# Regrouping the PSUM banks of the two attention score passes (two for the first, three for the second), with the ring counts, the row-maximum transfer and the split of the next input moved to suit

A Trainium2 kernel in raw Bass, reviewed for correctness before it was run.

## The reference

~~~python
import numpy as np
import jax
import jax.numpy as jnp
def _softmax(x, axis=-1):
    return jax.nn.softmax(x, axis=axis)
def _gelu(x):
    return jax.nn.gelu(x, approximate=True)
def _silu(x):
    return jax.nn.silu(x)
def _sigmoid(x):
    return jax.nn.sigmoid(x)
def _layernorm(x, axis=-1, eps=1e-05):
    m = jnp.mean(x, axis=axis, keepdims=True)
    v = jnp.var(x, axis=axis, keepdims=True)
    return (x - m) / jnp.sqrt(v + eps)
def _scatter_add(tgt, idx, src, axis=0):
    return tgt.at[idx].add(src)
def _segment_sum(src, seg, n):
    return jax.ops.segment_sum(src, seg, n)
kernel_name = 'mk_seq_postln_d1_jaxref_r8_7b13cb'
def setup_inputs(seed: int=0):
    np.random.seed(seed)
    _w = jnp.asarray
    def _L0_attn_setup():
        import jax, jax.numpy as jnp
        import numpy as np
        B, S, HID = (1, 256, 512)
        NH, NKV = (32, 8)
        HD = HID // NH
        GROUPS = NH // NKV
        ROPE_THETA = 10000.0
        def _rope_cos_sin(seq_len, head_dim, dtype=jnp.float32):
            inv_freq = 1.0 / ROPE_THETA ** (jnp.arange(0, head_dim, 2, dtype=jnp.float32) / head_dim)
            t = jnp.arange(seq_len, dtype=jnp.float32)
            freqs = jnp.outer(t, inv_freq)
            emb = jnp.concatenate([freqs, freqs], axis=-1)
            return (jnp.cos(emb).astype(dtype), jnp.sin(emb).astype(dtype))
        def _rotate_half(x):
            x1, x2 = jnp.split(x, 2, axis=-1)
            return jnp.concatenate([-x2, x1], axis=-1)
        def _apply_rope(x, cos, sin):
            return x * cos[None, None] + _rotate_half(x) * sin[None, None]
        key = jax.random.key(seed)
        k1, k2, k3, k4, k5 = jax.random.split(key, 5)
        return {'hidden_states': jax.random.normal(k1, (B, S, HID), jnp.float32), 'Wq': jax.random.normal(k2, (NH * HD, HID), jnp.float32) * 0.02, 'Wk': jax.random.normal(k3, (NKV * HD, HID), jnp.float32) * 0.02, 'Wv': jax.random.normal(k4, (NKV * HD, HID), jnp.float32) * 0.02, 'Wo': jax.random.normal(k5, (HID, NH * HD), jnp.float32) * 0.02}
    _L0_attn_in = _L0_attn_setup()
    def _L0_ffn_setup():
        import jax, jax.numpy as jnp
        import numpy as np
        HID, INTER = (512, 1792)
        B, S = (2, 256)
        def _binary_diff_weight(w, base):
            d = w - base
            coeff = jnp.mean(jnp.abs(d))
            return base + coeff * jnp.sign(d)
        key = jax.random.key(seed)
        ks = jax.random.split(key, 7)
        return {'hidden_states': jax.random.normal(ks[0], (B, S, HID), dtype=jnp.float32), 'w1': jax.random.normal(ks[1], (INTER, HID), dtype=jnp.float32) * 0.02, 'mean_w1': jax.random.normal(ks[2], (INTER, HID), dtype=jnp.float32) * 0.02, 'w2': jax.random.normal(ks[3], (HID, INTER), dtype=jnp.float32) * 0.02, 'mean_w2': jax.random.normal(ks[4], (HID, INTER), dtype=jnp.float32) * 0.02, 'w3': jax.random.normal(ks[5], (INTER, HID), dtype=jnp.float32) * 0.02, 'mean_w3': jax.random.normal(ks[6], (INTER, HID), dtype=jnp.float32) * 0.02}
    _L0_ffn_in = _L0_ffn_setup()
    _d = {'L0_attn_hidden_states': _L0_attn_in['hidden_states'], 'L0_attn_Wq': _L0_attn_in['Wq'], 'L0_attn_Wk': _L0_attn_in['Wk'], 'L0_attn_Wv': _L0_attn_in['Wv'], 'L0_attn_Wo': _L0_attn_in['Wo'], 'L0_ffn_w1': _L0_ffn_in['w1'], 'L0_ffn_mean_w1': _L0_ffn_in['mean_w1'], 'L0_ffn_w2': _L0_ffn_in['w2'], 'L0_ffn_mean_w2': _L0_ffn_in['mean_w2'], 'L0_ffn_w3': _L0_ffn_in['w3'], 'L0_ffn_mean_w3': _L0_ffn_in['mean_w3']}
    _x0 = _d['L0_attn_hidden_states']
    _d['L0_attn_hidden_states'] = jax.random.normal(jax.random.fold_in(jax.random.key(seed), 1), (4, 512, 512), dtype=_x0.dtype)
    del _x0
    return _d
def reference(L0_attn_hidden_states, L0_attn_Wq, L0_attn_Wk, L0_attn_Wv, L0_attn_Wo, L0_ffn_w1, L0_ffn_mean_w1, L0_ffn_w2, L0_ffn_mean_w2, L0_ffn_w3, L0_ffn_mean_w3):
    def _L0_attn_ref(hidden_states, Wq, Wk, Wv, Wo):
        import jax, jax.numpy as jnp
        import numpy as np
        B, S, HID = (1, 256, 512)
        NH, NKV = (32, 8)
        HD = HID // NH
        GROUPS = NH // NKV
        ROPE_THETA = 10000.0
        def _rope_cos_sin(seq_len, head_dim, dtype=jnp.float32):
            inv_freq = 1.0 / ROPE_THETA ** (jnp.arange(0, head_dim, 2, dtype=jnp.float32) / head_dim)
            t = jnp.arange(seq_len, dtype=jnp.float32)
            freqs = jnp.outer(t, inv_freq)
            emb = jnp.concatenate([freqs, freqs], axis=-1)
            return (jnp.cos(emb).astype(dtype), jnp.sin(emb).astype(dtype))
        def _rotate_half(x):
            x1, x2 = jnp.split(x, 2, axis=-1)
            return jnp.concatenate([-x2, x1], axis=-1)
        def _apply_rope(x, cos, sin):
            return x * cos[None, None] + _rotate_half(x) * sin[None, None]
        bsz, q_len, _ = hidden_states.shape
        q = (hidden_states @ Wq.T).reshape(bsz, q_len, NH, HD).transpose(0, 2, 1, 3)
        k = (hidden_states @ Wk.T).reshape(bsz, q_len, NKV, HD).transpose(0, 2, 1, 3)
        v = (hidden_states @ Wv.T).reshape(bsz, q_len, NKV, HD).transpose(0, 2, 1, 3)
        cos, sin = _rope_cos_sin(q_len, HD, hidden_states.dtype)
        q = _apply_rope(q, cos, sin)
        k = _apply_rope(k, cos, sin)
        k = jnp.repeat(k, GROUPS, axis=1)
        v = jnp.repeat(v, GROUPS, axis=1)
        scale = 1.0 / jnp.sqrt(jnp.asarray(HD, hidden_states.dtype))
        logits = jnp.einsum('bhqd,bhkd->bhqk', q, k) * scale
        causal = jnp.tril(jnp.ones((q_len, q_len), dtype=bool))
        logits = jnp.where(causal[None, None], logits, jnp.finfo(logits.dtype).min)
        attn = jax.nn.softmax(logits, axis=-1)
        out = jnp.einsum('bhqk,bhkd->bhqd', attn, v)
        out = out.transpose(0, 2, 1, 3).reshape(bsz, q_len, NH * HD)
        return out @ Wo.T
    def _L0_ffn_ref(hidden_states, w1, mean_w1, w2, mean_w2, w3, mean_w3):
        import jax, jax.numpy as jnp
        import numpy as np
        HID, INTER = (512, 1792)
        B, S = (2, 256)
        def _binary_diff_weight(w, base):
            d = w - base
            coeff = jnp.mean(jnp.abs(d))
            return base + coeff * jnp.sign(d)
        W1 = _binary_diff_weight(w1, mean_w1)
        W2 = _binary_diff_weight(w2, mean_w2)
        W3 = _binary_diff_weight(w3, mean_w3)
        gate = jnp.einsum('bsh,ih->bsi', hidden_states, W1)
        up = jnp.einsum('bsh,ih->bsi', hidden_states, W3)
        h = jax.nn.silu(gate) * up
        return jnp.einsum('bsi,hi->bsh', h, W2)
    x = L0_attn_hidden_states
    x = _layernorm(x + _L0_attn_ref(x, L0_attn_Wq, L0_attn_Wk, L0_attn_Wv, L0_attn_Wo), axis=-1)
    x = _layernorm(x + _L0_ffn_ref(x, L0_ffn_w1, L0_ffn_mean_w1, L0_ffn_w2, L0_ffn_mean_w2, L0_ffn_w3, L0_ffn_mean_w3), axis=-1)
    return x
_drawn_inputs = setup_inputs
def setup_inputs(seed=0):
    import zlib
    import numpy as np
    out = dict(_drawn_inputs(seed))
    spreads = {}
    factors = {'L0_attn_Wq': 8.0, 'L0_attn_Wk': 8.0}
    for name, (base, spread) in spreads.items():
        noise = np.random.default_rng([zlib.crc32(name.encode()), seed]).standard_normal(out[name].shape)
        drawn = base * np.exp(spread * noise) if base else spread * noise
        out[name] = jnp.asarray(drawn.astype(out[name].dtype))
    for name, factor in factors.items():
        out[name] = (out[name] * factor).astype(out[name].dtype)
    return out
~~~

## The kernel before

This version passed the check below.

Parts that the change does not touch are left out, as marked.

~~~python
from contextlib import ExitStack
import numpy as np
import concourse.bass as bass
from concourse import mybir
F32 = mybir.dt.float32
F32R = mybir.dt.float32r
BF16 = mybir.dt.bfloat16
ALU = mybir.AluOpType
ACT = mybir.ActivationFunctionType
AX_X = mybir.AxisListType.X
P = 128
B, S, D = 4, 512, 512
NH, NKV, HD = 32, 8, 16
GH = NH // NKV
F = 1792
KT = D // P
QT = S // P
NT = F // P
SCALE = float(HD) ** -0.5
EPS = 1e-5
MASKED = -3.0e38
ROWS = 6 * HD
Q_PARTS = (0, 0, 1, 1, 0, 2)
K_PARTS = (0, 1, 0, 1, 2, 0)
U1 = [(0, 0, 4), (1, 0, 2), (1, 2, 2)] + [(t, h, 1) for t in (2, 3) for h in range(GH)]
U2 = [(t, h, 1) for t in (0, 1) for h in range(GH)] + [(2, 0, 2), (2, 2, 2), (3, 0, 4)]
NU = len(U1)
LAST2 = [max(n for n, u in enumerate(U2) if u[0] == t) for t in range(QT)]
LAG = 2
NCO = NT
V_TILE, K_TILE = 5, 4
PROJECT = {0: (V_TILE, "cur"), 1: (2, "cur"), 2: (3, "cur"), 4: (0, "nxt"), 5: (K_TILE, "nxt"), 6: (1, "nxt")}
PROJECT_AT = (3, 5, 7, 8)
TURN = {1: 0, 3: 1}
ROPES = {1: 3, 2: 4, 4: 5, 5: 6, 6: 7}
SPLIT_X = {(2, 10): (0, 1), (3, 9): (2,), (3, 10): (3,)}
FIRST = ((K_TILE, 0), (0, 1), (1, 2))
N_ROPE = 5
OUT_STEP = 4
def uses(prev, cur, nxt):
    have, order = {"prev": prev, "cur": cur, "nxt": nxt}, []
    for st in range(NKV):
# ... lines 43 to 53 left out
class Section:
    def __init__(self, b, prev, cur, nxt):
        self.b, self.prev, self.cur, self.nxt = b, prev, cur, nxt
        self.uses = uses(prev, cur, nxt)
# ... lines 58 to 66 left out
    def use(self, what, st):
        n = self.uses.get((what, st))
        return None if n is None else (self.g0 + n, (self.parity + n) % 2)
    def behind(self, st, lag):
        g = st - lag
        if g >= 0:
            return (self.b * NKV + g, g) if self.cur else None
        return (self.b * NKV + g, g + NKV) if self.prev else None
    def tile(self, st, lag):
        g = self.behind(st, lag)
        if g is None or g[1] % 2 == 0:
            return None
        d = st - lag
        j = (d - 1) // 2
        return (self.b * KT + j, j % KT, self.b + j // KT)
def split_tile(sec, st):
    k = {0: 0, 1: 1, 3: 2, 4: 3}.get(st)
    return None if k is None or not sec.prev else ((sec.b - 1) * KT + k, k)
class Run:
    def __init__(self, eng, section):
        self.eng, self.section = eng, section
BANKS_P1, BANK_P2, BANK_O, BANK_G = (0, 1, 5), 2, 4, 6
def hold(eng, semaphore, value, passed):
    eng.wait_ge(semaphore, value)
    if not isinstance(value, int):
        eng.sem_inc(passed, 1)
def layer(nc, xt, x, wqkv, wo, wall, cos, sin, ident, identf, mask, out):
    with ExitStack() as top:
        def sem(name):
            return top.enter_context(nc.semaphore(name))
# ... lines 97 to 160 left out
        stored = sem("stored")
        passed = sem("passed")
        PS = top.enter_context(nc.psum_tensor("PS", [P, 8, 512], F32))
        y = top.enter_context(nc.sbuf_tensor("y", [P, B * QT, D], F32))
        idf = top.enter_context(nc.sbuf_tensor("idf", [P, P], F32))
        asum = top.enter_context(nc.sbuf_tensor("asum", [P, 3, NCO], F32))
        few = top.enter_context(nc.sbuf_tensor("few", [P, 6, QT], F32))
        csum, coef, sd, mean, shift, rs = (few[:, n] for n in range(6))
        onesf = top.enter_context(nc.sbuf_tensor("onesf", [P, P], F32))
        bnst = top.enter_context(nc.sbuf_tensor("bnst", [P, QT, 6], F32))
        mv = top.enter_context(nc.sbuf_tensor("mv", [P, QT, 2], F32))
        BANK_Y = 4
        PAIRS = NT // 2
        UNITS = 2 * B
        def turn_bank(n):
            return n % 2 if n >= (B - 1) * KT else BANKS_P1[n % 3]
        TURN_X1 = (3, 4, 6, 7, 9, 10)
        FIRST_PAIR = (0, 1, 2, B, B - 1, B + 1, B + 2, B + 3)
        o_dram = nc.dram_tensor("o_dram", (KT, 2 * GH, 2 * HD, S), F32, kind="Internal").ap()
        inv_dram = nc.dram_tensor("inv_dram", (KT, 2 * GH, S), F32, kind="Internal").ap()
        k_dram = nc.dram_tensor("k_dram", (3, HD, NKV, S), BF16, kind="Internal").ap()
        with ExitStack() as ctx:
            def sb(name, shape, dt):
                return ctx.enter_context(nc.sbuf_tensor(name, shape, dt))
            NC = NH * HD + 2 * NKV * HD
            NM = 3 * GH * QT
# ... lines 187 to 190 left out
            Oc = sb("Oc", [P, KT, S], F32)
            den, inv = sb("den", [P, 2 * GH * S // P], F32), sb("inv", [P, 2 * GH * S // P], F32)
            Inv = sb("Inv", [P, S], F32)
            OH, OL = sb("OH", [P, KT, S], F32R), sb("OL", [P, KT, S], F32R)
# ... lines 195 to 198 left out
            with ExitStack() as first:
                def sb1(name, shape, dt):
                    return first.enter_context(nc.sbuf_tensor(name, shape, dt))
# ... lines 202 to 212 left out
                V = sb1("V", [P, QT, NKV, 2 * HD], F32)
            XH, XL = sb("XH", [P, KT, B, S], F32R), sb("XL", [P, KT, B, S], F32R)
# ... lines 215 to 234 left out
            with nc.Block() as block:
                @block.sync
                def _(sp):
# ... lines 238 to 283 left out
                    def section(sec):
                        b = sec.b
                        for st in range(NKV):
                            if not sec.cur and st == 0:
                                sp.wait_ge(p2_done, (B * NKV - 2) * NU)
                                load(0, 0)
                            if sec.nxt and st < NCO // 2:
                                load_co(b, 2 * st)
                                load_co(b, 2 * st + 1)
                            if sec.nxt and st == 1:
                                load_xt(b + 1, 0)
                                load_xt(b + 1, 1)
                            if st == 2 and sec.cur and sec.prev:
                                hold(sp, p2_done, b * NKV * NU, passed)
                                stack_k(b, 1)
                            ps = st - 1 if st else 7
                            r = ROPES.get(ps)
                            tile, who = PROJECT.get(ps, (None, "cur"))
                            mine = r is not None and sec.has(who)
                            if mine and ps in (4, 5, 6):
                                last = {4: 1, 5: 3, 6: 3}[ps]
                                hold(sp, p2_done, (b * NKV + last + 1) * NU, passed)
                            if mine and ps in (1, 2) and sec.prev:
                                last = {1: 5, 2: 7}[ps]
                                hold(sp, p2_done, (b * NKV + last + 1 - NKV) * NU, passed)
                            if mine:
                                stacks(tile, b + (who == "nxt"), r + b * N_ROPE, 0)
                            if sec.nxt and st == 3:
                                load_xt(b + 1, 2)
                                load_xt(b + 1, 3)
                            m = sec.use("max", st)
                            if m:
                                hold(sp, g_free, m[0] + 3, passed)
                                h = GH * sec.behind(st, 1)[1]
                                sp.dma_start(Qs[ROWS:ROWS + 3, h:h + GH, :], mT[:]).then_inc(max_in, 16)
                            t = sec.tile(st, 4)
                            if t:
                                hold(sp, den_inv, t[0] + 1, passed)
                                sp.dma_start(inv_dram[t[1]], inv[:]).then_inc(inv_kept, 16)
                            g = sec.behind(st, 3)
                            if g:
                                hold(sp, o_out, g[0] + 2, passed)
                                sp.dma_start(o_dram[g[1] // 2, GH * (g[1] % 2):GH * (g[1] % 2) + GH], Oe[:]
                                             ).then_inc(o_kept, 16)
                            if mine:
                                stacks(tile, b + (who == "nxt"), r + b * N_ROPE, 1)
                            t = sec.tile(st, 3)
                            if t:
                                hold(sp, o_kept, t[0] * 32 + 48, passed)
                                hold(sp, o_split, t[0] + 1, passed)
                                sp.dma_start(Oc[:, t[1], :], o_dram[t[1], :, 0:HD, :]).then_inc(o_in[t[1]], 16)
                                sp.dma_start(den[:], o_dram[t[1], :, HD, :].rearrange("h (c x) -> h c x", x=den.shape[1])
# ... lines 336 to 341 left out
                            t = sec.tile(st, 4)
# ... lines 343 to 366 left out
                def _(pool):
                    def weight_diff(it, par):
                        pool.wait_ge(w_in[par], (it + 1) * 48)
                        for t in range(3):
                            w = Wr[par][:, t]
                            pool.tensor_tensor(w[:, 0], w[:, 0], w[:, 1], ALU.subtract).then_inc(w_diff, 1)
                    def split_max(g):
                        m = negM[:, g[1] % 2]
                        hold(pool, max_in, g[0] * 16 + 16, passed)
                        hold(pool, p1_free, g[0] * NU + NU + 3, passed)
                        pool.tensor_copy(mp[:, 0], m).then_inc(max_part, 1)
                        pool.wait_ge(max_part, g[0] * 3 + 1)
                        pool.tensor_tensor(m, m, mp[:, 0], ALU.subtract).then_inc(max_part, 1)
                        hold(pool, max_part, g[0] * 3 + 2, passed)
                        pool.tensor_copy(mp[:, 1], m).then_inc(max_part, 1)
                        pool.wait_ge(max_part, g[0] * 3 + 3)
                        pool.tensor_tensor(mp[:, 2], m, mp[:, 1], ALU.subtract).then_inc(max_split, 1)
                    def rope_add(r, n):
                        pool.wait_ge(g_free, n + 3)
                        pool.tensor_tensor(rp[:, 0], rp[:, 0], rp[:, 1], ALU.add).then_inc(added, 1)
                    def remainder(r):
                        pool.wait_ge(hi_out, r + 1)
                        pool.tensor_tensor(rp[:, 1], rp[:, 0], parts[:, 0], ALU.subtract).then_inc(rest, 1)
                    def low(r):
                        pool.wait_ge(mid_out, r + 1)
                        pool.tensor_tensor(parts[:, 2], rp[:, 1], parts[:, 1], ALU.subtract).then_inc(lo_out, 1)
                    def split_x(b, k):
                        pool.wait_ge(xhigh, b * KT + k + 1)
                        pool.tensor_tensor(xL[:, k], xraw[:, k % 2], xH[:, k].bitcast(F32), ALU.subtract
# ... lines 396 to 400 left out
                    def section(sec):
                        b = sec.b
                        for st in range(NKV):
                            ps = st - 1 if st else 7
                            mine = ps in ROPES and sec.has(PROJECT[ps][1])
                            r = ROPES.get(ps, 0) + b * N_ROPE
                            if sec.behind(st, 1):
                                split_max(sec.behind(st, 1))
                            if mine:
                                rope_add(r, sec.use("project", ps)[0])
                            if mine:
                                remainder(r)
                            if sec.nxt and st < NCO // 2:
                                diff(b, 2 * st)
                            t = sec.tile(st, 5)
                            if t:
                                pool.wait_ge(o_in[t[1]], t[2] * 16 + 16)
                                pool.wait_ge(inv_in, t[0] * 16 + 16)
                                o = Oc[:, t[1], :]
                                pool.tensor_tensor(o, o, Inv[:], ALU.mult).then_inc(o_norm, 1)
                            if mine:
                                low(r)
                            if sec.nxt and st < NCO // 2:
                                diff(b, 2 * st + 1)
                            t = split_tile(sec, st)
                            if t:
                                pool.wait_ge(o_high, t[0] + 1)
                                pool.tensor_tensor(OL[:, t[1]], Oc[:, t[1]], OH[:, t[1]].bitcast(F32), ALU.subtract
                                                   ).then_inc(o_split, 1)
                            if sec.nxt and st in (2, 3):
                                split_x(b + 1, 2 * st - 4)
                                split_x(b + 1, 2 * st - 3)
                            if not sec.cur and st in (0, 4):
                                weight_diff(0, st // 4)
                        if sec.prev:
                            pool.wait_ge(std_out, b)
                            pool.tensor_tensor(shift[:], mean[:], rs[:], ALU.mult).then_inc(shift_out, 1)
                    for k in range(KT):
                        split_x(0, k)
                    sections(Run(pool, section))
                    with pool.Fori(1, PAIRS) as it:
                        weight_diff(it, 0)
                        weight_diff(it, 1)
                    for b in range(B):
                        pool.wait_ge(std2_out, b + 1)
                        pool.tensor_tensor(shift[:], mean[:], rs[:], ALU.mult).then_inc(shift2_out, 1)
                @block.scalar
                def _(act):
# ... lines 449 to 451 left out
                    def sigmoid(n, par):
                        act.wait_ge(gu_done, n * 2 + 1)
                        act.wait_ge(h_out, n + 1)
                        act.activation(sg[:, par], PS[:, 2 * par, :], ACT.Sigmoid).then_inc(sig_out, 1)
                    def std(b):
                        act.wait_ge(var2_out, b + 1)
# ... lines 458 to 476 left out
                    def turned_high(n):
                        act.wait_ge(t_done, n + 1)
                        act.activation(XH[:, n % KT, n // KT, :], PS[:, turn_bank(n), :], ACT.Copy).then_inc(t_high, 1)
                    def begin_ffn():
                        sigmoid(0, 0)
# ... lines 482 to 488 left out
                    def exp_unit(g, n):
                        t, h, m = U2[n]
                        w = S - P * t
                        act.wait_ge(p2_done, g[0] * NU + n + 1)
                        if h == 0:
                            act.wait_ge(pv_done, g[0] * QT + t + 1)
                        act.activation(Pt[:, t % 2, h:h + m, P * t:S],
                                       PS[:, BANK_P2 + (g[1] * NU + n) % 2, 0:m * w].rearrange("p (m w) -> p m w", m=m),
                                       ACT.Exp, scale=SCALE).then_inc(exped, 1)
                    def o_copy(g):
                        act.wait_ge(pv_done, g[0] * QT + QT + 2)
                        act.wait_ge(o_kept, g[0] * 16 + 16)
                        act.activation(Oe[:], PS[:, BANK_O, :], ACT.Copy).then_inc(o_out, 1)
                    def abs_sum(b, c):
                        act.wait_ge(co_diff, b * NCO + c + 1)
                        act.activation(co[:, c % 2, 1], co[:, c % 2, 0], ACT.Abs,
                                       accum_out=asum[:, b, c:c + 1]).then_inc(co_abs, 1)
                    def section(sec):
                        b = sec.b
                        for st in range(NKV):
                            ps = st - 1 if st else 7
                            mine = ps in ROPES and sec.has(PROJECT[ps][1])
                            r = ROPES.get(ps, 0) + b * N_ROPE
                            g = sec.behind(st, LAG)
                            for n in range(NU):
                                if g:
# ... lines 515 to 536 left out
                                if n == 6:
                                    t = split_tile(sec, st)
                                    if t:
                                        act.wait_ge(o_norm, t[0] + 2)
                                        act.activation(OH[:, t[1]], Oc[:, t[1]], ACT.Copy).then_inc(o_high, 1)
                            if not sec.cur and st == 3:
# ... lines 543 to 565 left out
                def _(dve):
# ... lines 567 to 581 left out
                    def silu(n, par):
# ... lines 583 to 589 left out
                        dve.wait_ge(fchain, a)
                        dve.tensor_tensor(hL[:, par], hf[:], hH[:, par].bitcast(F32), ALU.subtract).then_inc(h_out, 1)
                    def accumulate(n, b):
                        for t in range(QT):
                            yt = y[:, b * QT + t, :]
                            dve.wait_ge(y_done, n * QT + t + 1)
                            dve.wait_ge(y_free, n * QT + t + 1)
                            dve.tensor_tensor(yt, PS[:, BANK_Y + t, :], yt, ALU.add).then_inc(y_free, 1)
                    def norm(n, b):
                        for t in range(QT):
# ... lines 600 to 611 left out
                        if b == B - 1:
                            dve.wait_ge(std2_out, b + 1)
                            for t in (2, 3):
                                yt = y[:, b * QT + t, :]
                                dve.tensor_scalar(yt, yt, mv[:, t, 0:1], rs[:, t:t + 1], ALU.subtract,
                                                  ALU.mult).then_inc(normed_late, 1)
                    def pair(it, first, last):
                        if not first:
# ... lines 620 to 639 left out
                    FCH_PAIR = 3 * UNITS + 2 * 6
                    FCH_START = 1 + 2 * 3 + 3 + FCH_PAIR
                    def turned_low(n):
                        dve.wait_ge(t_high, n + 1)
                        dve.tensor_tensor(XL[:, n % KT, n // KT, :], PS[:, turn_bank(n), :],
                                          XH[:, n % KT, n // KT, :].bitcast(F32), ALU.subtract).then_inc(t_out, 1)
                    def coefficients():
                        dve.wait_ge(co_abs, 3 * NCO + 2)
                        flink(dve.tensor_reduce(csum[:, 0:3], asum[:], AX_X, ALU.add))
                    def means():
                        dve.wait_ge(coef_ps, 1)
                        dve.tensor_scalar(coef[:, 0:3], PS[:, BANKS_P1[2], 0:3], 1.0 / (F * D), None, ALU.mult).then_inc(coef_out, 1)
                        dve.wait_ge(coef_out, 1)
                    def begin_ffn():
                        silu(0, 0)
                        silu(1, 1)
                    links = [0, 0]
                    def link(ins):
                        ins.then_inc(chain, 1)
                        links[1] += 1
                        return links[0] + links[1]
                    def high_x(b, k):
                        dve.wait_ge(xt_in[k % 2], (b * 2 + k // 2 + 1) * 16)
                        dve.tensor_copy(xH[:, k, :], xraw[:, k % 2, :]).then_inc(xhigh, 1)
                    def rope_products(r, use, i):
                        ps, half = g_bank(use[1]), P // 2
                        if i == 0:
                            dve.wait_ge(g_done, use[0] + 1)
                            if not isinstance(r, int) or r:
                                dve.wait_ge(lo_out, r)
                            dve.tensor_tensor(rp[:, 0], ps, cs[:], ALU.mult)
                        elif i == 1:
                            dve.tensor_tensor(rp[0:half, 1], ps[half:P, :], sn[0:half, :], ALU.mult)
                        else:
                            dve.tensor_tensor(rp[half:P, 1], ps[0:half, :], sn[half:P, :], ALU.mult).then_inc(g_free, 1)
                    def maxima(g, n):
                        t, h, m = U1[n]
                        w = P * (t + 1)
                        dve.wait_ge(p1_done, g[0] * NU + n + 1)
                        for i in range(m):
                            bank = PS[:, BANKS_P1[(g[1] * NU + n) % 3], i * w:(i + 1) * w]
                            least = dve.tensor_tensor_reduce(masked[:, (g[1] * NU + n) % 3, i * w:(i + 1) * w], bank,
                                                             mkw[:, S - w:S], -1.0, -MASKED,
                                                             ALU.add, ALU.min, negM[:, g[1] % 2, h + i, t:t + 1])
                        least.then_inc(p1_free, 1)
                    def max_copy(g, use):
                        dve.wait_ge(g_done, use[0] + 1)
                        dve.wait_ge(max_in, g[0] * 16 + 16)
                        dve.tensor_copy(mT[:], g_bank(use[1]).bitcast(BF16)[0:NM, 0:P]).then_inc(g_free, 1)
                    def turn_copy(half, use):
                        dve.wait_ge(g_done, use[0] + 1)
                        dve.tensor_copy(V[:, :, 4 * half:4 * half + 4, 0:HD],
                                        g_bank(use[1])[:, 0:2 * P].rearrange("p (t h d) -> p t h d", t=QT, d=HD)
                                        ).then_inc(g_free, 1)
                    def add_out(b, t, use):
                        yt = y[:, b * QT + t, :]
                        if t == 0:
                            dve.wait_ge(xn_in, B * 16)
                        dve.wait_ge(g_done, use[0] + 1)
                        dve.tensor_tensor(yt, g_bank(use[1]), yt, ALU.add).then_inc(g_free, 1)
                    def statistics(b, t, use):
                        yt = y[:, b * QT + t, :]
# ... lines 702 to 711 left out
                    def first_tile(r, n):
                        for i in range(3):
                            rope_products(r, (n, n % 2), i)
                        dve.wait_ge(g_free, n + 3)
                        dve.tensor_tensor(rp[:, 0], rp[:, 0], rp[:, 1], ALU.add).then_inc(added, 1)
                        dve.wait_ge(hi_out, r + 1)
# ... lines 718 to 720 left out
                    CH_SECTION = 2 * QT + 1
                    CH_FIRST = 2 * KT
                    def section(sec):
# ... lines 724 to 729 left out
                        for st in range(NKV):
                            g = (b * NKV + st, st) if sec.cur else None
                            t = sec.tile(st, 4)
                            if not sec.cur and st == 0:
                                coefficients()
                            for n in range(NU):
# ... lines 736 to 751 left out
                                if n == 4 and t:
                                    dve.wait_ge(den_in, t[0] * 16 + 16)
                                    dve.wait_ge(o_norm, t[0] + 1)
                                    dve.reciprocal(inv[:], den[:]).then_inc(den_inv, 1)
                                if not sec.cur and st == 0 and n == TURN_X1[0]:
# ... lines 757 to 773 left out
                                if n == 9 and use and st not in ROPES:
                                    dve.wait_ge(g_done, use[0] + 1)
                                    dve.tensor_copy(vT[:], g_bank(use[1])).then_inc(g_free, 1)
                            if not sec.cur and st == 1:
                                weights(0, 0, 2)
                            if not sec.cur and st == 3:
                                begin_ffn()
                            if st == NKV - 1 and sec.prev:
                                dve.wait_ge(std_out, b)
                                for t in (2, 3):
                                    yt = y[:, (b - 1) * QT + t, :]
                                    dve.tensor_scalar(yt, yt, mv[:, t, 0:1], rs[:, t:t + 1], ALU.subtract,
                                                      ALU.mult).then_inc(x1_out, 1)
                        assert not full or links[1] == CH_SECTION
                    dve.memset(V[:], 1.0).then_inc(ready0, 1)
                    dve.memset(Ks[:], 1.0).then_inc(ready0, 1)
                    dve.memset(mp_all[:], 0.0).then_inc(ready0, 1)
                    dve.memset(onesf[:], 1.0).then_inc(ready0, 1)
                    dve.memset(mkw[:, 0:S - P], 0.0)
                    for ring in (g_free, exped, pv_done, co_abs, h_out):
                        dve.sem_inc(ring, 2)
                    for ring, free in ((p1_free, 3), (o_out, 1), (o_norm, 1), (o_kept, 16), (max_in, 16), (o_split, 4),
                                       (y_free, 16)):
                        dve.sem_inc(ring, free)
                    for k in range(KT):
                        high_x(0, k)
                        dve.wait_ge(wq_in[k], 16)
                        a = link(dve.tensor_copy(wqH[:, k], raw_q[:, k]))
# ... lines 802 to 807 left out
                    sections(Run(dve, section))
                    pair(0, True, False)
                    with dve.Fori(1, PAIRS - 1) as it:
                        pair(it, False, False)
                    pair(PAIRS - 1, False, True)
                @block.tensor
                def _(pe):
# ... lines 815 to 818 left out
                    def gate_up(n, n3, par, wpar, b):
                        pe.wait_ge(h_out, n + 1)
                        for t in range(2):
                            pe.wait_ge(w_out, n3 + t + 1)
# ... lines 823 to 827 left out
                    def down(n, n3, par, wpar):
                        pe.wait_ge(h_out, n + 3)
                        pe.wait_ge(w_out, n3 + 3)
                        for t in range(QT):
                            if isinstance(n, int) and n == 0 and t == 2:
                                pe.wait_ge(g_free, Section(B, True, False, False).use("out", NKV - 1)[0] + 3)
                            pe.wait_ge(y_free, n * QT + t + 13)
                            c = slice(P * t, P * (t + 1))
                            three(PS[:, BANK_Y + t, :], hH[:, par, c], hL[:, par, c], WH[wpar][:, 2], WL[wpar][:, 2],
                                  0, 1).then_inc(y_done, 1)
                    def first_pair():
                        for u in range(UNITS):
                            if u == 1 or u > 2:
                                n = u + 2 if u == 1 else u + 1
                                if n == B:
                                    pe.wait_ge(t_out, B * KT)
                                of = FIRST_PAIR[n] if n < UNITS else UNITS
                                gate_up(n, 3 * (of // B), n % 2, of // B % 2, of % B)
# ... lines 846 to 856 left out
                    def turn_x1(n):
                        k, b = n % KT, n // KT
                        for t in range(QT):
                            m = pe.transpose(PS[:, turn_bank(n), P * t:P * (t + 1)], y[:, b * QT + t, P * k:P * (k + 1)],
                                             idf[:])
                        m.then_inc(t_done, 1)
                    def turn_early(n):
                        if n >= 3:
                            pe.wait_ge(t_out, n - 2)
                        turn_x1(n)
                    def turn_last(half):
                        if half == 0:
                            pe.wait_ge(h_out, 5)
                            pe.wait_ge(x1_out, B * QT)
                        for n in range((B - 1) * KT + 2 * half, (B - 1) * KT + 2 * half + 2):
                            if half:
                                pe.wait_ge(t_out, n - 1)
                            turn_x1(n)
                    def begin_ffn():
                        pe.wait_ge(t_out, (B - 1) * KT)
                        gate_up(0, 0, 0, 0, 0)
                        pe.wait_ge(exped, B * NKV * NU + 2)
                        gate_up(1, 0, 1, 0, 1)
                        gate_up(2, 0, 0, 0, 2)
                    def project(b, tile, use, k):
                        if k == 0:
                            pe.wait_ge(g_free, use[0] + 1)
                        pe.wait_ge(xsplit, b * KT + k + 1)
                        c = slice(P * tile, P * (tile + 1))
# ... lines 886 to 888 left out
                    def turn(half, use, v_use):
                        hold(pe, g_free, use[0] + 1, passed)
                        hold(pe, g_free, v_use + 3, passed)
                        rows = slice(64 * half, 64 * half + 64)
                        for t in range(QT):
                            m = pe.transpose(g_bank(use[1])[:, 64 * t:64 * (t + 1)], vT[rows, P * t:P * (t + 1)],
                                             idf[rows, rows])
                        m.then_inc(g_done, 1)
                    def pass1(g, n):
                        t, h0, m = U1[n]
                        w = P * (t + 1)
                        bank = PS[:, BANKS_P1[(g[1] * NU + n) % 3], :]
                        pe.wait_ge(p1_free, g[0] * NU + n + (3 if g[1] + n == 0 else 1))
                        for i in range(m):
                            last = pe.matmul(bank[:, i * w:(i + 1) * w], Qs[0:ROWS, GH * g[1] + h0 + i, P * t:P * (t + 1)],
                                             Ks[0:ROWS, g[1], 0:w], start=True, stop=True)
                        last.then_inc(p1_done, 1)
                    def max_transpose(g, use):
                        pe.wait_ge(max_split, g[0] + 1)
                        pe.wait_ge(g_free, use[0] + 1)
                        pe.transpose(g_bank(use[1]).bitcast(BF16)[:, 0:P], mp_all[:], idb[:]).then_inc(g_done, 1)
                    def pass2(g, n):
                        t, h0, m = U2[n]
                        w = S - P * t
                        bank = PS[:, BANK_P2 + (g[1] * NU + n) % 2, :]
                        pe.wait_ge(exped, g[0] * NU + n + 1)
                        if n == 0:
                            pe.wait_ge(max_in, g[0] * 16 + 32)
                        for i in range(m):
                            pe.matmul(bank[:, i * w:(i + 1) * w], Ks[0:ROWS + 3, g[1], P * t:P * (t + 1)],
                                      Qs[0:ROWS + 3, GH * g[1] + h0 + i, P * t:S], start=True, stop=False)
                            last = pe.matmul(bank[:, i * w:i * w + P], mk, idb[:], start=False, stop=True)
                        last.then_inc(p2_done, 1)
                    def pv(g, t):
                        if t == 0:
                            pe.wait_ge(o_out, g[0] + 1)
                        pe.wait_ge(exped, g[0] * NU + LAST2[t] + 3)
                        for h in range(GH):
                            last = pe.matmul(PS[32 * h:32 * (h + 1), BANK_O, P * t:S], V[:, t, g[1], :],
                                             Pt[:, t % 2, h, P * t:S], start=(t == 0), stop=(t == QT - 1),
                                             tile_position=(0, 32 * h))
                        last.then_inc(pv_done, 1)
                    def project_out(b, t, use, k):
                        if k == 0:
                            pe.wait_ge(g_free, use[0] + 1)
                            if t == 0:
                                pe.wait_ge(wsplit, 2 * KT)
                        pe.wait_ge(o_split, b * KT + k + 5)
                        c = slice(P * t, P * (t + 1))
                        m = three(g_bank(use[1]), OH[:, k, c], OL[:, k, c], woH[:, k], woL[:, k], k, KT)
                        if k == KT - 1:
                            m.then_inc(g_done, 1)
                    def section(sec):
                        b = sec.b
                        for st in range(NKV):
# ... lines 944 to 953 left out
                            for n in range(NU):
# ... lines 955 to 962 left out
                                if n in PROJECT_AT and up:
                                    tile, who = PROJECT[st]
                                    project(b + (who == "nxt"), tile, up, PROJECT_AT.index(n))
                                if not sec.cur and st < 2 and n in TURN_X1:
                                    m = 6 * st + TURN_X1.index(n)
                                    if m == 0:
                                        pe.wait_ge(p1_free, B * NKV * NU + 3)
                                        pe.wait_ge(fchain, 1)
                                        pe.matmul(PS[:, BANKS_P1[2], 0:3], onesf[:], csum[:, 0:3], start=True, stop=True
                                                  ).then_inc(coef_ps, 1)
                                        pe.wait_ge(x1_out, (B - 1) * QT)
                                    if m == 2:
                                        pe.wait_ge(coef_out, 1)
                                    turn_early(m)
                                if n == 6 and g2:
                                    pv(g2, 0)
                                if n == 9 and g2:
                                    pv(g2, 1)
# ... lines 981 to 983 left out
                                if out_use:
                                    for k in ({1: (0,), 2: (1,), 3: (2, 3)} if st == 7 else {7: (0,), 9: (1,), 10: (2, 3)}
                                              ).get(n, ()):
                                        project_out(b - 1, st - OUT_STEP, out_use, k)
                                if n == 3 and sec.use("max", st):
                                    max_transpose(sec.behind(st, 1), sec.use("max", st))
                            if not sec.cur and st == 2:
                                begin_ffn()
# ... lines 992 to 998 left out
                    sections(Run(pe, section))
                    pe.wait_ge(o_out, B * NKV + 1)
                    first_pair()
                    with pe.Fori(1, PAIRS - 1) as it:
# ... lines 1003 to 1029 left out
_ORDER = ("xt", "x", "wqkv", "wo", "wall", "cos", "sin", "ident", "identf", "mask")
def kernel(**inputs):
# ... lines 1032 to 1036 left out
    args = [nc.dram_tensor(k, a.shape, mybir.dt.from_np(a.dtype), kind="ExternalInput").ap() for k, a in arrays.items()]
    out = nc.dram_tensor("out", (B, P, QT, D), F32, kind="ExternalOutput").ap()
# ... lines 1039 to 1042 left out
~~~

## The change

The change gives the second score pass, whose results ScalarE exponentiates, a ring of three PSUM banks, and cuts the first pass to two. Bank numbers follow the running unit count `g[0] * NU + n`, so both rings continue across sections and the extra wait at a section's first unit goes away. The row-maximum DMA is issued earlier in each SP step, and GpSimd splits the next section's input one step later but ahead of the rope sum. The aim is to let TensorE run further ahead of the exponentials.

~~~diff
--- before.py
+++ after.py
@@ -84,9 +84,9 @@
     return None if k is None or not sec.prev else ((sec.b - 1) * KT + k, k)
 class Run:
     def __init__(self, eng, section):
         self.eng, self.section = eng, section
-BANKS_P1, BANK_P2, BANK_O, BANK_G = (0, 1, 5), 2, 4, 6
+BANKS_P1, BANKS_P2, BANK_O, BANK_G = (0, 1), (2, 3, 5), 4, 6
 def hold(eng, semaphore, value, passed):
     eng.wait_ge(semaphore, value)
     if not isinstance(value, int):
         eng.sem_inc(passed, 1)
@@ -172,9 +172,9 @@
         BANK_Y = 4
         PAIRS = NT // 2
         UNITS = 2 * B
         def turn_bank(n):
-            return n % 2 if n >= (B - 1) * KT else BANKS_P1[n % 3]
+            return n % 2
         TURN_X1 = (3, 4, 6, 7, 9, 10)
         FIRST_PAIR = (0, 1, 2, B, B - 1, B + 1, B + 2, B + 3)
         o_dram = nc.dram_tensor("o_dram", (KT, 2 * GH, 2 * HD, S), F32, kind="Internal").ap()
         inv_dram = nc.dram_tensor("inv_dram", (KT, 2 * GH, S), F32, kind="Internal").ap()
@@ -295,8 +295,13 @@
                                 load_xt(b + 1, 1)
                             if st == 2 and sec.cur and sec.prev:
                                 hold(sp, p2_done, b * NKV * NU, passed)
                                 stack_k(b, 1)
+                            m = sec.use("max", st)
+                            if m:
+                                hold(sp, g_free, m[0] + 3, passed)
+                                h = GH * sec.behind(st, 1)[1]
+                                sp.dma_start(Qs[ROWS:ROWS + 3, h:h + GH, :], mT[:]).then_inc(max_in, 16)
                             ps = st - 1 if st else 7
                             r = ROPES.get(ps)
                             tile, who = PROJECT.get(ps, (None, "cur"))
                             mine = r is not None and sec.has(who)
@@ -310,13 +315,8 @@
                                 stacks(tile, b + (who == "nxt"), r + b * N_ROPE, 0)
                             if sec.nxt and st == 3:
                                 load_xt(b + 1, 2)
                                 load_xt(b + 1, 3)
-                            m = sec.use("max", st)
-                            if m:
-                                hold(sp, g_free, m[0] + 3, passed)
-                                h = GH * sec.behind(st, 1)[1]
-                                sp.dma_start(Qs[ROWS:ROWS + 3, h:h + GH, :], mT[:]).then_inc(max_in, 16)
                             t = sec.tile(st, 4)
                             if t:
                                 hold(sp, den_inv, t[0] + 1, passed)
                                 sp.dma_start(inv_dram[t[1]], inv[:]).then_inc(inv_kept, 16)
@@ -372,9 +372,9 @@
                             pool.tensor_tensor(w[:, 0], w[:, 0], w[:, 1], ALU.subtract).then_inc(w_diff, 1)
                     def split_max(g):
                         m = negM[:, g[1] % 2]
                         hold(pool, max_in, g[0] * 16 + 16, passed)
-                        hold(pool, p1_free, g[0] * NU + NU + 3, passed)
+                        hold(pool, p1_free, g[0] * NU + NU + 2, passed)
                         pool.tensor_copy(mp[:, 0], m).then_inc(max_part, 1)
                         pool.wait_ge(max_part, g[0] * 3 + 1)
                         pool.tensor_tensor(m, m, mp[:, 0], ALU.subtract).then_inc(max_part, 1)
                         hold(pool, max_part, g[0] * 3 + 2, passed)
@@ -405,8 +405,11 @@
                             mine = ps in ROPES and sec.has(PROJECT[ps][1])
                             r = ROPES.get(ps, 0) + b * N_ROPE
                             if sec.behind(st, 1):
                                 split_max(sec.behind(st, 1))
+                            if sec.nxt and st in (3, 4):
+                                split_x(b + 1, 2 * st - 6)
+                                split_x(b + 1, 2 * st - 5)
                             if mine:
                                 rope_add(r, sec.use("project", ps)[0])
                             if mine:
                                 remainder(r)
@@ -426,11 +429,8 @@
                             if t:
                                 pool.wait_ge(o_high, t[0] + 1)
                                 pool.tensor_tensor(OL[:, t[1]], Oc[:, t[1]], OH[:, t[1]].bitcast(F32), ALU.subtract
                                                    ).then_inc(o_split, 1)
-                            if sec.nxt and st in (2, 3):
-                                split_x(b + 1, 2 * st - 4)
-                                split_x(b + 1, 2 * st - 3)
                             if not sec.cur and st in (0, 4):
                                 weight_diff(0, st // 4)
                         if sec.prev:
                             pool.wait_ge(std_out, b)
@@ -492,9 +492,9 @@
                         act.wait_ge(p2_done, g[0] * NU + n + 1)
                         if h == 0:
                             act.wait_ge(pv_done, g[0] * QT + t + 1)
                         act.activation(Pt[:, t % 2, h:h + m, P * t:S],
-                                       PS[:, BANK_P2 + (g[1] * NU + n) % 2, 0:m * w].rearrange("p (m w) -> p m w", m=m),
+                                       PS[:, BANKS_P2[(g[0] * NU + n) % 3], 0:m * w].rearrange("p (m w) -> p m w", m=m),
                                        ACT.Exp, scale=SCALE).then_inc(exped, 1)
                     def o_copy(g):
                         act.wait_ge(pv_done, g[0] * QT + QT + 2)
                         act.wait_ge(o_kept, g[0] * 16 + 16)
@@ -647,9 +647,9 @@
                         dve.wait_ge(co_abs, 3 * NCO + 2)
                         flink(dve.tensor_reduce(csum[:, 0:3], asum[:], AX_X, ALU.add))
                     def means():
                         dve.wait_ge(coef_ps, 1)
-                        dve.tensor_scalar(coef[:, 0:3], PS[:, BANKS_P1[2], 0:3], 1.0 / (F * D), None, ALU.mult).then_inc(coef_out, 1)
+                        dve.tensor_scalar(coef[:, 0:3], PS[:, BANKS_P1[1], 0:3], 1.0 / (F * D), None, ALU.mult).then_inc(coef_out, 1)
                         dve.wait_ge(coef_out, 1)
                     def begin_ffn():
                         silu(0, 0)
                         silu(1, 1)
@@ -676,9 +676,9 @@
                         t, h, m = U1[n]
                         w = P * (t + 1)
                         dve.wait_ge(p1_done, g[0] * NU + n + 1)
                         for i in range(m):
-                            bank = PS[:, BANKS_P1[(g[1] * NU + n) % 3], i * w:(i + 1) * w]
+                            bank = PS[:, BANKS_P1[(g[0] * NU + n) % 2], i * w:(i + 1) * w]
                             least = dve.tensor_tensor_reduce(masked[:, (g[1] * NU + n) % 3, i * w:(i + 1) * w], bank,
                                                              mkw[:, S - w:S], -1.0, -MASKED,
                                                              ALU.add, ALU.min, negM[:, g[1] % 2, h + i, t:t + 1])
                         least.then_inc(p1_free, 1)
@@ -789,11 +789,11 @@
                     dve.memset(Ks[:], 1.0).then_inc(ready0, 1)
                     dve.memset(mp_all[:], 0.0).then_inc(ready0, 1)
                     dve.memset(onesf[:], 1.0).then_inc(ready0, 1)
                     dve.memset(mkw[:, 0:S - P], 0.0)
-                    for ring in (g_free, exped, pv_done, co_abs, h_out):
+                    for ring in (g_free, pv_done, co_abs, h_out):
                         dve.sem_inc(ring, 2)
-                    for ring, free in ((p1_free, 3), (o_out, 1), (o_norm, 1), (o_kept, 16), (max_in, 16), (o_split, 4),
+                    for ring, free in ((p1_free, 2), (exped, 3), (o_out, 1), (o_norm, 1), (o_kept, 16), (max_in, 16), (o_split, 4),
                                        (y_free, 16)):
                         dve.sem_inc(ring, free)
                     for k in range(KT):
                         high_x(0, k)
@@ -860,10 +860,10 @@
                             m = pe.transpose(PS[:, turn_bank(n), P * t:P * (t + 1)], y[:, b * QT + t, P * k:P * (k + 1)],
                                              idf[:])
                         m.then_inc(t_done, 1)
                     def turn_early(n):
-                        if n >= 3:
-                            pe.wait_ge(t_out, n - 2)
+                        if n >= 2:
+                            pe.wait_ge(t_out, n - 1)
                         turn_x1(n)
                     def turn_last(half):
                         if half == 0:
                             pe.wait_ge(h_out, 5)
@@ -874,9 +874,9 @@
                             turn_x1(n)
                     def begin_ffn():
                         pe.wait_ge(t_out, (B - 1) * KT)
                         gate_up(0, 0, 0, 0, 0)
-                        pe.wait_ge(exped, B * NKV * NU + 2)
+                        pe.wait_ge(exped, B * NKV * NU + 3)
                         gate_up(1, 0, 1, 0, 1)
                         gate_up(2, 0, 0, 0, 2)
                     def project(b, tile, use, k):
                         if k == 0:
@@ -896,10 +896,10 @@
                         m.then_inc(g_done, 1)
                     def pass1(g, n):
                         t, h0, m = U1[n]
                         w = P * (t + 1)
-                        bank = PS[:, BANKS_P1[(g[1] * NU + n) % 3], :]
-                        pe.wait_ge(p1_free, g[0] * NU + n + (3 if g[1] + n == 0 else 1))
+                        bank = PS[:, BANKS_P1[(g[0] * NU + n) % 2], :]
+                        pe.wait_ge(p1_free, g[0] * NU + n + 1)
                         for i in range(m):
                             last = pe.matmul(bank[:, i * w:(i + 1) * w], Qs[0:ROWS, GH * g[1] + h0 + i, P * t:P * (t + 1)],
                                              Ks[0:ROWS, g[1], 0:w], start=True, stop=True)
                         last.then_inc(p1_done, 1)
@@ -909,9 +909,9 @@
                         pe.transpose(g_bank(use[1]).bitcast(BF16)[:, 0:P], mp_all[:], idb[:]).then_inc(g_done, 1)
                     def pass2(g, n):
                         t, h0, m = U2[n]
                         w = S - P * t
-                        bank = PS[:, BANK_P2 + (g[1] * NU + n) % 2, :]
+                        bank = PS[:, BANKS_P2[(g[0] * NU + n) % 3], :]
                         pe.wait_ge(exped, g[0] * NU + n + 1)
                         if n == 0:
                             pe.wait_ge(max_in, g[0] * 16 + 32)
                         for i in range(m):
@@ -921,9 +921,9 @@
                         last.then_inc(p2_done, 1)
                     def pv(g, t):
                         if t == 0:
                             pe.wait_ge(o_out, g[0] + 1)
-                        pe.wait_ge(exped, g[0] * NU + LAST2[t] + 3)
+                        pe.wait_ge(exped, g[0] * NU + LAST2[t] + 4)
                         for h in range(GH):
                             last = pe.matmul(PS[32 * h:32 * (h + 1), BANK_O, P * t:S], V[:, t, g[1], :],
                                              Pt[:, t % 2, h, P * t:S], start=(t == 0), stop=(t == QT - 1),
                                              tile_position=(0, 32 * h))
@@ -965,14 +965,14 @@
                                     project(b + (who == "nxt"), tile, up, PROJECT_AT.index(n))
                                 if not sec.cur and st < 2 and n in TURN_X1:
                                     m = 6 * st + TURN_X1.index(n)
                                     if m == 0:
-                                        pe.wait_ge(p1_free, B * NKV * NU + 3)
+                                        pe.wait_ge(p1_free, B * NKV * NU + 2)
                                         pe.wait_ge(fchain, 1)
-                                        pe.matmul(PS[:, BANKS_P1[2], 0:3], onesf[:], csum[:, 0:3], start=True, stop=True
+                                        pe.matmul(PS[:, BANKS_P1[1], 0:3], onesf[:], csum[:, 0:3], start=True, stop=True
                                                   ).then_inc(coef_ps, 1)
                                         pe.wait_ge(x1_out, (B - 1) * QT)
-                                    if m == 2:
+                                    if m == 1:
                                         pe.wait_ge(coef_out, 1)
                                     turn_early(m)
                                 if n == 6 and g2:
                                     pv(g2, 0)
~~~

## The check

The check is the build for the chip, then a run in the instruction-level simulator with its race detector on. The run must end, and the outputs must be finite and agree with the reference within bounds. The ways it can end:

A. it passes
B. a data race: two accesses to the same memory (SBUF, PSUM or DRAM) that nothing orders, a PSUM bank conflict among them
C. a semaphore race: a wait that different increments can meet, or an increment or clear that is not ordered with a wait and can change what the wait sees
D. deadlock or hang: instructions wait on each other for ever, whether the build finds the cycle, the simulator stops, or the run times out
E. NaN or inf turns up in an output or on the way
F. wrong values: finite, but they differ from the reference by more than the check allows
G. a read of memory that was never written or still holds another tile's data, or an access out of bounds
H. the build refuses the kernel: no space, an operand or instruction that the hardware rules do not allow, or a check of the builder such as low-precision accumulation
I. the chip stops the program with an error

## The review, before the run

**Ring counts.** `NU` is 11, so a section has 88 units.
- `p1_free` starts at 2. `pass1` waits for `g[0] * NU + n + 1`, so unit n-2 is freed, which is right for two banks. `split_max` and the coefficient matmul wait for all units with `+ 2`.
- `exped` starts at 3. `pass2` waits for `g[0] * NU + n + 1`, so unit n-3 is read, which is right for three banks. `pv` moves to `LAST2[t] + 4` and `begin_ffn` to `+ 3`, both correct.

**Bank 5.** It now belongs to pass 2. `down` writes it as `BANK_Y + 1`, after `pe.wait_ge(exped, B * NKV * NU + 3)` in PE order. Safe.

**Turns and coefficients.** `turn_bank` is `n % 2`, and `turn_early` waits `t_out >= n - 1`, so turn n-2 has been read. The coefficients sit in bank 1, first reused by turn 1, which waits `coef_out`. Safe. `turn_last` already used banks 0 and 1.

**Max DMA moved up in SP.** It needs `max_copy` of the same step, which depends on `max_split` and PE slot 3. No visible part of that chain needs this step's `stacks`. In step 3, `load_xt(b + 1, 2)` now also follows the max DMA, and DVE's `high_x` for k=2 at slot 9 needs that load. This is live if `max_copy` sits before slot 9, which the hidden lines should show.

**`split_x` moved.** k=0,1 run in step 3 and k=2,3 in step 4. `project` first needs k=0 at step 4 slot 3 and k=2 at slot 7. GpSimd reaches them after `split_max`, which needs only the previous group. In step 3 the split precedes `rope_add`, so the chain through `hi_out` to SP still covers the reuse of `xraw`.

**Bank index.** This is the place that deserves the least trust. `g[0]` is `self.b * NKV + g`. Several lines exist only because `b` can be a loop register:
- `hold` tests `if not isinstance(value, int)`, and its values in the section code are built from `b`.
- `rope_products` tests `not isinstance(r, int)`, with `r = ROPES.get(ps, 0) + b * N_ROPE`.
- `use` keeps a separate `parity` beside `g0`, and `link` adds `links[0]` to `links[1]`.
- `Run` carries `eng`, which a `Fori` over the middle sections would need.

The old code indexed its banks by `g[1]`, a Python integer. It paid for the reset with `(3 if g[1] + n == 0 else 1)`, because 88 % 3 = 1.

The new code evaluates `BANKS_P1[(g[0] * NU + n) % 2]` and `BANKS_P2[(g[0] * NU + n) % 3]`. With a register `b`, the subscript of a Python tuple is an expression and not an integer, so the builder stops. No constant could replace it for P2, since trips b=1 and b=2 need different banks. If `sections` unrolls in Python, the indices are integers and the rings are right.

**`masked`.** If the sections are unrolled, a second weakness appears. `maxima` still writes slot `(g[1] * NU + n) % 3`. The last unit of a section (87) and the first of the next (0) both take slot 0, columns 0:512. The old wait of 3 put every earlier free before that first unit. The new wait, `88 + 0 + 1` against an initial 2, covers only units 0 to 86. From section 0 to 1, no visible line orders these two DVE writes. The rotation of a discarded output suggests that such writes count as a race.

**PSUM collisions.** The Trainium skill's PSUM page forbids two engines in one bank and quadrant at once. With integer indices, writer and reader use the same formula and their semaphores order them.

**Numerics.** Arithmetic, shapes and dtypes are unchanged. No new unwritten read was found.

Chances: A 0.20, B 0.25, C 0.02, D 0.05, E 0.01, F 0.02, G 0.01, H 0.43, I 0.01.

Forecast: H

## The result

The version failed with a data race.

~~~text
RaceCondition: Single-core race (core 0)
WRITE(masked) without proper synchronization with prior op WRITE(masked) which is DVE instruction #329, but this WRITE is only synchronized with DVE instructions through #328.
Prior Instruction I-3163 : DVE TENSOR_TENSOR_REDUCE_ADD_MIN wait:S[p1_done]>=88 out=[dt.bfloat16@masked_set:[[1536, 128], [1, 512]], dt.float32@negM_set+31:[[32, 128], [1, 1]]] in=[dt.float32@PS_set+512:[[4096, 128], [1, 512]], dt.bfloat16@mkw_set:[[512, 128], [1, 512]], 300000000000000000000000000000000000000, -1] isa_opcode=174 verify=True op_name=TENSOR_TENSOR_REDUCE_ADD_MIN rd1_en=True subdim=0 shape=CustomDveShape.TTSS imm2=0.0 row=1 perf_max=0 stateful=False 
Current Instruction I-3165 : DVE TENSOR_TENSOR_REDUCE_ADD_MIN wait:S[p1_done]>=89 out=[dt.bfloat16@masked_set:[[1536, 128], [1, 128]], dt.float32@negM_set:[[32, 128], [1, 1]]] in=[dt.float32@PS_set:[[4096, 128], [1, 128]], dt.bfloat16@mkw_set+384:[[512, 128], [1, 128]], 300000000000000000000000000000000000000, -1] isa_opcode=174 verify=True op_name=TENSOR_TENSOR_REDUCE_ADD_MIN rd1_en=True subdim=0 shape=CustomDveShape.TTSS imm2=0.0 row=1 perf_max=0 stateful=False 
~~~

## The repair

A later version passed the same check. Against the failing version:

~~~diff
--- before.py
+++ after.py
@@ -672,19 +672,19 @@
                             dve.tensor_tensor(rp[0:half, 1], ps[half:P, :], sn[0:half, :], ALU.mult)
                         else:
                             dve.tensor_tensor(rp[half:P, 1], ps[0:half, :], sn[half:P, :], ALU.mult).then_inc(g_free, 1)
                     def maxima(g, n):
                         t, h, m = U1[n]
                         w = P * (t + 1)
                         dve.wait_ge(p1_done, g[0] * NU + n + 1)
                         for i in range(m):
                             bank = PS[:, BANKS_P1[(g[0] * NU + n) % 2], i * w:(i + 1) * w]
-                            least = dve.tensor_tensor_reduce(masked[:, (g[1] * NU + n) % 3, i * w:(i + 1) * w], bank,
+                            least = dve.tensor_tensor_reduce(masked[:, (g[0] * NU + n) % 2, i * w:(i + 1) * w], bank,
                                                              mkw[:, S - w:S], -1.0, -MASKED,
                                                              ALU.add, ALU.min, negM[:, g[1] % 2, h + i, t:t + 1])
                         least.then_inc(p1_free, 1)
                     def max_copy(g, use):
                         dve.wait_ge(g_done, use[0] + 1)
                         dve.wait_ge(max_in, g[0] * 16 + 16)
                         dve.tensor_copy(mT[:], g_bank(use[1]).bitcast(BF16)[0:NM, 0:P]).then_inc(g_free, 1)
                     def turn_copy(half, use):
                         dve.wait_ge(g_done, use[0] + 1)
~~~

## Why

**The fault.** `maxima` writes the elementwise output of each reduction to `masked[:, (g[1] * NU + n) % 3, ...]`. The change left that line alone but altered what ordered it. `NU` is 11 and a section has 8 groups, so a section has 88 units, and 88 % 3 is 1. `g[1]` restarts at 0 in each section, so the slot sequence does not continue across the boundary.

- The last unit of section 0 has g[0] = 7, g[1] = 7, n = 10. It is unit 87, and 87 % 3 = 0.
- The first unit of section 1 has g[0] = 8, g[1] = 0, n = 0. It is unit 88 in the running count, but its slot is 0 % 3 = 0.

Two successive units therefore write slot 0. The tool message matches. The prior instruction waits for `S[p1_done]>=88`, writes `masked_set` at offset 0 over 512 columns and reads bank 1 (`PS_set+512`). The current one waits for `S[p1_done]>=89` and writes 128 columns at the same offset, which is i = 0 of `U1[0]`.

**What the second write knows.** The semaphore path to it is as follows. DVE waits for `p1_done`, which TensorE raises for unit 88 in `pass1`, after `pe.wait_ge(p1_free, g[0] * NU + n + 1)`. That wait is for 89. `p1_free` starts at 2, so 87 frees suffice, those of units 0 to 86. The free of unit 87 is not among them. The tool says so: the prior write is DVE instruction #329, and the current one is synchronized only through #328.

**Why the earlier version passed.** There the ring started at 3 and the first unit of a section waited for `g[0] * NU + n + (3 if g[1] + n == 0 else 1)`. For unit 88 that is 91, which takes 88 frees, so unit 87 was included. That special case protected the bank reset and the `masked` reset together. The change gave the banks a continuous index, dropped the special case, and left `masked` on the restarting index.

Inside a section the old slot formula stays safe. Unit N waits for the frees up to N-2, and its slot was last written by N-3. Only the first unit of a later section breaks it. The same sum applies at each later boundary; the message shows only the first.

**The repair.** One line changes, to `masked[:, (g[0] * NU + n) % 2, ...]`. Unit 87 then uses slot 1 and unit 88 slot 0. In general unit N reuses the slot of N-2, whose free is exactly what the `pass1` wait covers. This restores an ordering the semaphores already carry, so it cures the fault and does not silence the check.

Either half of the edit should be enough, not run. With `% 2` the choice of `g[0]` or `g[1]` gives the same slot, since 88 is even. With `g[0]` and `% 3`, unit 88 takes slot 1, last written by unit 85.

**What is not involved.** The `BANKS_P2` ring, the `exped` counts, the turns, the coefficients, the earlier max DMA and the moved `split_x` are unchanged in the version that passed.

The evidence does not show how `sections` expands `b`. It shows that the build accepted the bank subscripts with `g[0]`.

## On a chip

Probably only the checker objects: no printed line reads `masked`, so the order in which its two writes land would not reach the output, and the two reductions write different `negM` elements. This rests on the printed code, parts of which are left out. The VectorE page warns that an unsynchronized read after a write on the same engine can be stale, but it gives no measurement of two writes.

## The review in hindsight

The review named the cause and chose another letter. Its `masked` paragraph has the two units, the shared slot 0, the wait of `88 + 0 + 1` against an initial 2, the coverage of "only units 0 to 86" and the section 0 to 1 boundary, all as the tool reported them.

What went wrong is the weight put on the premise of "With a register `b`, the subscript of a Python tuple is an expression and not an integer, so the builder stops." The review took `hold`'s `isinstance` test, the `parity` field and `Run` as signs that `b` is a register in the lines that index the banks. Such guards show that a helper allows for a non-integer value, not that any call here passes one. The lines that expand `sections` are left out, so the premise could not be checked. H still got 0.43 against 0.25 for B.

The `masked` sum could be done from printed lines, among them the slot formula, the new wait and the new initial count. Section 0 followed by section 1 breaks it once the kernel builds. A was also left at 0.20, although nothing printed ordered the two writes.

The lines it accepted on the P1 and P2 rings, the turns and `split_x`, and the max DMA that it accepted on a condition, stand unchanged in the version that passed.

## What to carry to other kernels

When a ring's depth or its waits change, list every buffer indexed by the old or the new count, discarded outputs included, and recompute for each which earlier write the new wait covers. A special wait at a loop or section start may protect more than one buffer, so before removing it check each index that restarts there, with the last unit of one section and the first of the next. In this run the race detector wanted a semaphore path between two VectorE writes to the same SBUF bytes; program order on that engine did not count.
